# A change to a kernel

A Trainium2 kernel in raw Bass. Each change is traced through the code before it is run; then its result is given, and at the end why.

## The inputs

From the reference program:

~~~python
kernel_name = 'mk_conv_preact_d2_conv_nchw256_r2_78ec61'
_drawn_inputs = setup_inputs
def setup_inputs(seed: int=0):
    np.random.seed(seed)
    _w = jnp.asarray
    def _rec_inputs():
        import jax
        import jax.numpy as jnp
        _gk = jax.random.key(seed)
        x = -0.0003929 + 0.9999 * jax.random.normal(jax.random.fold_in(_gk, 1), (16, 128, 32, 32), jnp.float32)
        return x
    x = _rec_inputs()
    def _L0_conv_setup():
        import math
        import jax, jax.numpy as jnp
        from jax import lax
        import numpy as np
        DN = ('NCHW', 'OIHW', 'NCHW')
        key = jax.random.key(seed)
        k0, k1, k2, k3, k4, k5 = jax.random.split(key, 6)
        n, c, h, w = (16, 128, 32, 32)
        x = jax.random.normal(k0, (n, c, h, w), jnp.float32)
        b1 = math.sqrt(3.0 / h)
        p1 = jax.random.uniform(k1, (h, c // 8), jnp.float32, -b1, b1)
        p3 = jax.random.normal(k2, (c, 1, 9, 9), jnp.float32) * 0.05
        p4 = jax.random.normal(k3, (c, 4, 5, 1), jnp.float32) * 0.05
        b5 = math.sqrt(3.0 / (c * w // 8))
        p5 = jax.random.uniform(k4, (c // 8, w, 1, 3 * c), jnp.float32, -b5, b5)
        p6 = jax.random.normal(k5, (c, 1, 1, 3), jnp.float32) * 0.3
        return {'x': x, 'p1': p1, 'p3': p3, 'p4': p4, 'p5': p5, 'p6': p6}
    _L0_conv_all = _L0_conv_setup()
    _L0_conv_in = {k: v for k, v in _L0_conv_all.items() if k in ('p1', 'p3', 'p4', 'p5', 'p6')}
    del _L0_conv_all
    def _L1_conv_setup():
        import jax, jax.numpy as jnp
        import numpy as np
        BN_EPS = 1e-05
        def _haar_details(x):
            B, C, H, W = x.shape
            xb = x.reshape(B, C, H // 2, 2, W // 2, 2)
            p = xb[:, :, :, 0, :, 0]
            q = xb[:, :, :, 0, :, 1]
            r = xb[:, :, :, 1, :, 0]
            s = xb[:, :, :, 1, :, 1]
            cH = (p + q - r - s) * 0.5
            cV = (p - q + r - s) * 0.5
            cD = (p - q - r + s) * 0.5
            return (cH, cV, cD)
        key = jax.random.key(seed)
        k1, k2 = jax.random.split(key)
        B, C, H, W = (8, 128, 64, 64)
        x = jax.random.normal(k1, (B, C, H, W), dtype=jnp.float32)
        conv_w = jax.random.normal(k2, (C, 4 * C), dtype=jnp.float32) * (1.0 / np.sqrt(4 * C))
        gamma = jnp.ones((C,), dtype=jnp.float32)
        beta = jnp.zeros((C,), dtype=jnp.float32)
        return {'x': x, 'conv_w': conv_w, 'gamma': gamma, 'beta': beta}
    _L1_conv_all = _L1_conv_setup()
    _L1_conv_in = {k: v for k, v in _L1_conv_all.items() if k in ('conv_w', 'gamma', 'beta')}
    del _L1_conv_all
    return {'x': x, 'L0_conv_p1': _L0_conv_in['p1'], 'L0_conv_p3': _L0_conv_in['p3'], 'L0_conv_p4': _L0_conv_in['p4'], 'L0_conv_p5': _L0_conv_in['p5'], 'L0_conv_p6': _L0_conv_in['p6'], 'L1_conv_conv_w': _L1_conv_in['conv_w'], 'L1_conv_gamma': _L1_conv_in['gamma'], 'L1_conv_beta': _L1_conv_in['beta']}
def setup_inputs(seed=0):
    import zlib
    import numpy as np
    out = dict(_drawn_inputs(seed))
    spreads = {'L1_conv_gamma': (1.0, 0.2), 'L1_conv_beta': (0.0, 0.1)}
    factors = {}
    for name, (base, spread) in spreads.items():
        noise = np.random.default_rng([zlib.crc32(name.encode()), seed]).standard_normal(out[name].shape)
        drawn = base * np.exp(spread * noise) if base else spread * noise
        out[name] = jnp.asarray(drawn.astype(out[name].dtype))
    for name, factor in factors.items():
        out[name] = (out[name] * factor).astype(out[name].dtype)
    return out
~~~

## The kernel

This version passes the check below. Parts that the changes do not touch are left out, as marked.

~~~python
import concourse.bass as bass
from concourse import mybir
from contextlib import ExitStack
F32 = mybir.dt.float32
F32R = mybir.dt.float32r
ALU = mybir.AluOpType
ACT = mybir.ActivationFunctionType
N, C, H, W = 16, 128, 32, 32
HW = H * W
CI = 4
G = C // CI
E = 16
KD, KX, K4 = 9, 9, 5
NF = 3 * C
J = W // 2
JP = J + 2
NO = N + 1
TAPS = 5
NB, GB = 4, 8
JC, JL = 4, 4
GN_EPS = 1e-5
BN_EPS = 1e-5
HALF = HW // 2
ZP = J + 2
WARM, WARM_LAST = 13, 3
PIECES = [(0, slice(0, HALF)), (0, slice(HALF, HW))] + [(n, slice(0, HW)) for n in range(1, N)]
STORES = [(0, 1), (1, 2)] + [(n, n + 2) for n in range(2, N, 2)]
LATE = 6
XR = 3
WR, SR = 4, 3
WCOLS = TAPS * C + C
LATE_STATS = (2, 1, 2, 1, 2, 1, 2, 1)
AGGR_AT, ST1_AT, GST_AT = 8, 12, 15
P5_RAW_CONV, P5_AT = 7, 15
D_AT = (11, 19, 27)
RELOAD_IN_B = 4
def build(nc, x, p1_blk_in, taps_in, p5_in, p6, w_in, gamma, beta, out):
    ctx = ExitStack()
    with ctx:
        def sem(name):
            return ctx.enter_context(nc.semaphore(name))
        base = -(-nc.sbuf_base // 32) * 32
        whole = ctx.enter_context(nc.sbuf_tensor("whole", [128, (nc.sbuf_top - base) // 4 - 8], F32))
        cursor = [base]
        def put(name, shape, dtype=F32):
            t = nc.alloc_sbuf_tensor_at(name, [128] + list(shape), dtype, offset=cursor[0])
            n = 4
            for k in shape:
                n *= k
            cursor[0] += -(-n // 32) * 32
            return t
# ... lines 52 to 57 left out
        sty = put("sty", [N, 12])
# ... lines 59 to 61 left out
        rs1 = put("rs1", [3, N])
        st2 = put("st2", [2, 12])
        mv2 = put("mv2", [2, 2])
        gs2 = put("gs2", [2, 2])
        rs2 = put("rs2", [2, 5])
        fin = put("fin", [8])
        minus_half = put("minus_half", [1])
# ... lines 69 to 72 left out
        cursor[0] = region_t
        p5_hi = put("p5_hi", [JC, NF], F32R)
        p5_lo = put("p5_lo", [JC, NF], F32R)
# ... lines 76 to 78 left out
        cursor[0] = at_x
# ... lines 80 to 82 left out
        def groups_below(end):
            return -(-(end - region_t) // one_group)
        p5_groups = groups_below(end_raw)
        x_groups = [groups_below(at_x + 4 * HW * 2 * (k + 1)) for k in range(N // 2)]
        cursor[0] = end_t
        d_split = put("d_split", [NO, 2, JC, C], F32R)
        end_d = cursor[0]
        cursor[0] = end_t
        y_sb = put("y_sb", [N, HW])
        assert cursor[0] <= end_d
        cursor[0] = end_t
# ... lines 94 to 99 left out
        cursor[0] = end_d
        s_f = put("s_f", [WR, WCOLS])
        at_s = cursor[0]
        s_hi = put("s_hi", [SR, WCOLS], F32R)
        s_lo = put("s_lo", [SR, WCOLS], F32R)
        at_t3 = cursor[0]
# ... lines 106 to 108 left out
        t4_out = put("t4_out", [2, JL, JC, GB, NO])
        at_d = cursor[0]
        d_sb = put("d_sb", [JC, CI, GB, NO])
# ... lines 112 to 116 left out
        cursor[0] = end_d
# ... lines 118 to 122 left out
        cursor[0] = at_s
        t6_hi = put("t6_hi", [3, C], F32R)
        t6_lo = put("t6_lo", [3, C], F32R)
        u_sb = put("u_sb", [2, NF])
        q6 = put("q6", [NF])
        zh = put("zh", [2, ZP, W])
        assert cursor[0] <= at_t3
        cursor[0] = at_t3
        g1_first = put("g1_first", [HW])
        assert cursor[0] <= at_t4
        cursor[0] = at_t4
        g2_hi = put("g2_hi", [HW], F32R)
        g2_lo = put("g2_lo", [HW], F32R)
        w_hi = put("w_hi", [5, C], F32R)
        w_lo = put("w_lo", [5, C], F32R)
        assert cursor[0] <= at_d
        cursor[0] = at_d
# ... lines 140 to 142 left out
        bank = [ctx.enter_context(nc.psum_tensor(f"bank{i}", [128, 512], F32)) for i in range(4)]
        wide = [ctx.enter_context(nc.psum_tensor(f"wide{i}", [128, 1024], F32)) for i in range(2)]
        ps_t1 = bank
        ps_t3 = [wide[0][:, 0:J * NO], wide[0][:, 512:512 + J * NO]]
        ps_t4 = [wide[1][:, 0:J * NO], wide[1][:, 512:512 + J * NO]]
        ps_t5, ps_t6, ps_z, ps_st = bank
        ps_o, ps_y = wide
        names = ("const ones pads zeros w_raw p5_raw p6_in p1_in xa x_used t1_mm t1_hi t1_f t1_lo "
                 "w_det w_f w_hi w_lo s_hi s_lo conv t3_hi t3_lo t4_mm t4_ev d_hi d_lo p5_hi p5_lo u_part "
                 "st1 gst_mm gst gst_q rs1 t5 u_act u t6_mm t6_hi t6_lo g1_f g1_hi g1_lo o_half o_mm x1 "
                 "st2 st2_mm st2_v st2_r g2_hi g2_f g2_lo z_mm z_ev zh y_mm y_rd y sty "
                 "fin_s fin_q fin relu res dve pool stored").split()
        s = {n: sem("s_" + n) for n in names}
        x_in = [sem(f"s_x_in{k}") for k in range(N // 2)]
        x_in_first = sem("s_x_in_first")
        d_in = [sem(f"s_d_in{b}") for b in range(NB)]
        s_in = [sem(f"s_s_in{r}") for r in range(WR)]
        def chained(eng, name):
            count = [0]
            def link(ins):
                count[0] += 1
                ins.then_inc(s[name], 1)
                eng.wait_ge(s[name], count[0])
            return link
        def columns_apart(v):
            return v.rearrange("p (r j b) -> p r b j", j=J, b=2)
        def g1_f(n):
            return y_sb[:, n, :] if n else g1_first[:, :]
        def rows_of(v):
            return v.rearrange("p (r b j) -> p r b j", j=J, b=2)
        def split_product(ps, w, m, start, stop):
            nc.tensor.matmul(ps, w[0], m[0], start=start, stop=False)
            nc.tensor.matmul(ps, w[0], m[1], start=False, stop=False)
            return nc.tensor.matmul(ps, w[1], m[0], start=False, stop=stop)
        def t5_bank(k):
            return (ps_t5, ps_z, ps_st)[k] if k < 3 else ps_t5
        def split_views(b, jc):
            def pick(part):
                v = d_split[:, :, part, jc, 4 * GB * b:4 * GB * b + 4 * GB]
                return v.rearrange("p n (g co) -> p n co g", co=CI)
            return d_sb[:, jc].rearrange("p co g n -> p n co g"), pick(0), pick(1)
        block = ctx.enter_context(nc.Block())
        def reload_x(eng, k):
            eng.dma_start(x_sb[:, 2 * k:2 * k + 2, :],
                          x[2 * k:2 * k + 2].rearrange("n c h w -> c n (h w)")).then_inc(x_in[k], 16)
        def load_x(eng, dst, n0, n1, done):
            for ci in (0, 2, 1, 3):
                eng.dma_start(dst[G * ci:G * ci + G],
                              x[n0:n1].rearrange("n (g c) h w -> c g n (h w)", c=CI)[ci]).then_inc(done, 16)
        def load_taps(eng, g):
            eng.dma_start(s_f[:, g % WR, :], taps_in[g]).then_inc(s_in[g % WR], 16)
        def shuffle(eng, b):
            for jl in range(JL):
                for co in range(CI):
                    eng.dma_start(
                        d_sb[32 * jl:32 * jl + 32, :, co, :, :].rearrange("p j g n -> p j (g n)"),
                        t4_out[32 * co:32 * co + 32, b % 2, jl].rearrange("p j g n -> p j (g n)")
                        ).then_inc(d_in[b], 16)
        @block.sync
        def _(sp):
            load_x(sp, x_slot[0][:, 0:1, :], 0, 1, x_in_first)
            sp.dma_start(p1_blk[:, :], p1_blk_in).then_inc(s["p1_in"], 16)
            load_x(sp, x_slot[0][:, 1:2, :], 1, 2, x_in[0])
            for k in range(1, N // 2):
                if k >= XR:
                    sp.wait_ge(s["x_used"], 4 * (k - XR + 1))
                load_x(sp, x_slot[k % XR][:, :, :], 2 * k, 2 * k + 2, x_in[k])
                if k == 3:
                    sp.dma_start(p6_sb[:, :], p6.rearrange("c a b d -> c (a b d)")).then_inc(s["p6_in"], 16)
                    sp.dma_start(gb[:, 0:1], gamma.rearrange("(c a) -> c a", a=1),
                                 allow_slow_non_contiguous=True).then_inc(s["p6_in"], 16)
                    sp.dma_start(gb[:, 1:2], beta.rearrange("(c a) -> c a", a=1),
                                 allow_slow_non_contiguous=True).then_inc(s["p6_in"], 16)
                elif k >= N // 2 - 3:
                    load_taps(sp, k - (N // 2 - 3))
            def shuffle_batch(b):
                sp.wait_ge(s["t4_ev"], GB * (b + 1))
                if b == 0:
                    sp.wait_ge(s["x_used"], 2 * N)
                else:
                    sp.wait_ge(s["d_lo"], b)
                shuffle(sp, b)
            for g in range(3, G):
                if g >= WR:
                    sp.wait_ge(s["s_lo"], g - WR + 1)
                load_taps(sp, g)
                if g == P5_RAW_CONV + WR + 1:
                    sp.wait_ge(s["conv"], p5_groups)
                    sp.dma_start(p5_raw[:, :, :], p5_in).then_inc(s["p5_raw"], 16)
                for k in range(RELOAD_IN_B):
                    if g == max(x_groups[k], P5_AT + JC + 2) + WR + k:
                        sp.wait_ge(s["conv"], x_groups[k])
                        sp.wait_ge(s["p5_lo"], JC)
                        reload_x(sp, k)
                for b in range(NB - 1):
                    if g == GB * (b + 1) + 1 + WR:
                        shuffle_batch(b)
            shuffle_batch(NB - 1)
            sp.wait_ge(s["d_lo"], NB)
            sp.dma_start(w_raw[:, :, :], w_in).then_inc(s["w_raw"], 16)
            for k in range(RELOAD_IN_B, N // 2):
                reload_x(sp, k)
            for n, end in STORES:
                sp.wait_ge(s["res"], end + 1)
                sp.dma_start(out[n:end].rearrange("n c h w -> c n (h w)"),
                             x_sb[:, n:end, :]).then_inc(s["stored"], 16)
            sp.wait_ge(s["stored"], 16 * len(STORES))
        @block.gpsimd
        def _(pool):
# ... lines 252 to 271 left out
            def t1_low(i):
                at = (i - 1) % NO
                pool.wait_ge(s["t1_f"], i + 1)
                pool.tensor_tensor(t1[:, :, 1, 2:2 + J, at].rearrange("p g j -> p j g"), t1_f[i % 2][:, :, :],
                                   t1[:, :, 0, 2:2 + J, at].bitcast(F32).rearrange("p g j -> p j g"),
                                   ALU.subtract).then_inc(s["t1_lo"], 1)
            for i in range(NO):
                t1_low(i)
            pool.wait_ge(s["gst"], 1)
            pool.tensor_tensor(rs1[:, 1, :], rs1[:, 0, :], minus_half[:, :].broadcast_to([128, N]),
                               ALU.pow).then_inc(s["gst_q"], 1)
            pool.wait_ge(s["s_lo"], G)
            for t in (g1_hi, g1_lo):
                v = t[:, :].bitcast(F32).rearrange("p (i w) -> p i w", w=W)
                pool.memset(v[:, 0:H + 2:H + 1, :], 0.0).then_inc(s["zeros"], 1)
            def w_forms():
                pool.wait_ge(s["w_det"], 1)
                w1, w2, w3, minus_w1 = (w_det[:, k, :] for k in range(4))
                pool.tensor_tensor(w_f[:, 1, :], w2, w3, ALU.add)
                link(pool.tensor_tensor(w_f[:, 3, :], w2, w3, ALU.subtract))
                pool.tensor_tensor(w_f[:, 2, :], w1, w_f[:, 1, :], ALU.subtract)
                link(pool.tensor_tensor(w_f[:, 4, :], minus_w1, w_f[:, 3, :], ALU.subtract))
                pool.tensor_tensor(w_f[:, 1, :], w1, w_f[:, 1, :], ALU.add)
                pool.tensor_tensor(w_f[:, 3, :], minus_w1, w_f[:, 3, :], ALU.add).then_inc(s["w_f"], 1)
            def g1_low(n):
                pool.wait_ge(s["g1_hi"], n + 1)
                pool.tensor_tensor(g1_lo[:, W:W + HW], y_sb[:, n, :], g1_hi[:, W:W + HW].bitcast(F32),
                                   ALU.subtract).then_inc(s["g1_lo"], 1)
            def norm_factors(n):
                b = n % 2
                mean, m2, var, rstd, bias = gs2[:, b, 0:1], *(rs2[:, b, i:i + 1] for i in (0, 1, 3, 4))
                pool.wait_ge(s["st2_v"], n + 1)
                link(pool.tensor_tensor(m2, mean, mean, ALU.mult))
                link(pool.tensor_tensor(var, gs2[:, b, 1:2], m2, ALU.subtract))
                link(pool.tensor_scalar(var, var, 0.0, GN_EPS, ALU.max, ALU.add))
                link(pool.tensor_tensor(rstd, var, minus_half[:, :], ALU.pow))
                pool.tensor_scalar(bias, mean, -1.0, rstd, ALU.mult, ALU.mult).then_inc(s["st2_r"], 1)
            def z_columns(n):
                pool.wait_ge(s["z_ev"], n + 1)
                if n >= 2:
                    pool.wait_ge(s["y"], n - 1)
                rows = zh[:, n % 2, 1:J + 1, :].rearrange("p i (b j) -> p i b j", b=2)
                pool.tensor_tensor(rows[:, :, 0, :], z3[:, n % 2], zp[:, :, 0:J], ALU.add)
                link(pool.tensor_tensor(rows[:, :, 1, :], z3[:, n % 2], zp[:, :, 2:ZP], ALU.add))
                pool.tensor_copy(zh[:, n % 2, 0:ZP:ZP - 1, :],
                                 zh[:, n % 2, 1:J + 1:J - 1, :]).then_inc(s["zh"], 1)
            def g2_low(n):
                pool.wait_ge(s["g2_f"], n + 1)
                pool.tensor_tensor(g2_lo[:, :], y_sb[:, n, :], g2_hi[:, :].bitcast(F32),
                                   ALU.subtract).then_inc(s["g2_lo"], 1)
            for t in range(N + 2):
                if 1 <= t < N:
# ... lines 324 to 332 left out
                if t == 1:
                    pool.wait_ge(s["w_hi"], 1)
                    pool.tensor_tensor(w_lo[:, :, :], w_f[:, :, :], w_hi[:, :, :].bitcast(F32),
                                       ALU.subtract).then_inc(s["w_lo"], 1)
            pool.wait_ge(s["fin_s"], 1)
            pool.tensor_tensor(fin[:, 4:5], fin[:, 2:3], minus_half[:, :], ALU.pow).then_inc(s["fin_q"], 1)
        @block.scalar
        def _(act):
            def t1_high(i):
                ps = ps_t1[i % 4][:, :].rearrange("p (j g) -> p j g", g=G)
                act.wait_ge(s["t1_mm"], i + 1)
                act.copy(t1[:, :, 0, 2:2 + J, (i - 1) % NO].rearrange("p g j -> p j g"), ps).then_inc(s["t1_hi"], 1)
                if i >= 2:
                    act.wait_ge(s["t1_lo"], i - 1)
                act.copy(t1_f[i % 2][:, :, :], ps).then_inc(s["t1_f"], 1)
            def split_high(g):
                act.wait_ge(s_in[g % WR], 16 * (g // WR + 1))
                if g >= SR:
                    act.wait_ge(s["t4_mm"], g - SR + 1)
                act.copy(s_hi[:, g % SR, :], s_f[:, g % WR, :]).then_inc(s["s_hi"], 1)
            for i in range(NO):
                t1_high(i)
            def t4_evacuate(g):
                b = g // GB
                act.wait_ge(s["t4_mm"], g + 1)
                if g == GB:
                    act.wait_ge(s["x_used"], 2 * N)
                if b >= 2 and g % GB == 0:
                    act.wait_ge(d_in[b - 2], 16 * JL * CI)
                act.copy(t4_out[:, b % 2, :, :, g % GB, :].rearrange("p jl jc n -> p jc jl n"),
                         ps_t4[g % 2].rearrange("p (jc jl n) -> p jc jl n", jc=JC, jl=JL)).then_inc(s["t4_ev"], 1)
            def d_high(b, jc):
                act.wait_ge(d_in[b], 16 * JL * CI)
                if b == 0 and jc == 0:
                    act.wait_ge(s["x_used"], 2 * N)
                src, hi, _ = split_views(b, jc)
                act.copy(hi, src).then_inc(s["d_hi"], 1)
            split_high(0)
            for g in range(G):
                if g + 1 < G:
                    split_high(g + 1)
                act.wait_ge(s["conv"], g + 1)
                if g >= 2:
                    act.wait_ge(s["t4_mm"], g - 1)
                act.copy(t3_hi[:, g % 2, :], ps_t3[g % 2]).then_inc(s["t3_hi"], 1)
                if g >= 1:
                    t4_evacuate(g - 1)
                if P5_AT <= g < P5_AT + JC:
                    jc = g - P5_AT
                    act.wait_ge(s["p5_raw"], 16)
                    act.copy(p5_hi[:, jc, :], p5_raw[:, jc, :]).then_inc(s["p5_hi"], 1)
                for b in range(NB - 1):
                    if D_AT[b] <= g < D_AT[b] + JC:
                        d_high(b, g - D_AT[b])
            t4_evacuate(G - 1)
            for jc in range(JC):
                d_high(NB - 1, jc)
            def middle_of_u(k):
                act.wait_ge(s["t5"], k + 1)
                if k >= 3:
                    act.wait_ge(s["t6_mm"], k - 2)
                scale = p6_sb[:, 1:2] if k == 0 else a6[:, 1, k - 1:k]
                dst = q6[:, :] if k == 0 else u_sb[:, k % 2, :]
                act.activation(dst, t5_bank(k)[:, 0:NF], ACT.Identity, scale=scale).then_inc(s["u_act"], 1)
            def g1_full(n):
                act.wait_ge(x_in[n // 2], 16 * CI + 16)
                if n >= 1:
                    act.wait_ge(s["t5"], n + 2)
                act.activation(g1_f(n), x_sb[:, n, :], ACT.Identity, bias=rs1[:, 2, n:n + 1],
                               scale=rs1[:, 1, n:n + 1]).then_inc(s["g1_f"], 1)
            def g1_high(n):
                act.wait_ge(s["g1_f"], n + 1)
                if n >= 1:
                    act.wait_ge(s["o_mm"], n)
                act.copy(g1_hi[:, W:W + HW], g1_f(n)).then_inc(s["g1_hi"], 1)
            def t6_high(n):
                act.wait_ge(s["t6_mm"], n + 1)
                if n >= 1:
                    act.wait_ge(s["o_mm"], n)
                act.copy(t6_hi[:, :, :], ps_t6[:, 0:NF].rearrange("p (k c) -> p k c", k=3)).then_inc(s["t6_hi"], 1)
            def averages(n):
                act.wait_ge(s["st2_mm"], n + 1)
                act.copy(gs2[:, n % 2, :], ps_st[:, 0:2]).then_inc(s["st2_v"], 1)
            def z_evacuate(n):
                z = ps_z[:, 0:J * J].rearrange("p (i j) -> p i j", i=J)
                act.wait_ge(s["z_mm"], n + 1)
                if n >= 1:
                    act.wait_ge(s["zh"], n)
                act.copy(zp[:, :, 1:J + 1], z)
                act.copy(zp[:, :, 0:ZP:ZP - 1], z[:, :, 0:J:J - 1])
                act.mul(z3[:, n % 2], z, 3.0).then_inc(s["z_ev"], 1)
            def g2_full_and_high(n):
                act.wait_ge(s["st2_r"], n + 1)
                act.wait_ge(s["g1_lo"], n + 1)
                norm = dict(bias=rs2[:, n % 2, 4:5], scale=rs2[:, n % 2, 3:4])
                if n >= 1:
                    act.wait_ge(s["y_mm"], n)
                pixels = columns_apart(x_sb[:, n, :])
                act.activation(rows_of(g2_hi[:, :]), pixels, ACT.Identity, **norm).then_inc(s["g2_hi"], 1)
                act.activation(rows_of(y_sb[:, n, :]), pixels, ACT.Identity, **norm).then_inc(s["g2_f"], 1)
            act.wait_ge(s["rs1"], 1)
            act.wait_ge(s["p5_lo"], JC)
            g1_full(0)
            middle_of_u(0)
            middle_of_u(1)
            act.wait_ge(s["s_lo"], G)
            g1_high(0)
            for t in range(N + 2):
                if 1 <= t < N:
                    g1_high(t)
                if t < N:
                    t6_high(t)
                if t + 2 <= N:
                    middle_of_u(t + 2)
                if 1 <= t <= N:
                    averages(t - 1)
                if t >= 2:
                    z_evacuate(t - 2)
                if 1 <= t <= N:
                    g2_full_and_high(t - 1)
                if t == 0:
                    act.wait_ge(s["w_raw"], 16)
# ... lines 455 to 457 left out
                elif t == 1:
                    act.wait_ge(s["w_f"], 1)
                    act.copy(w_hi[:, :, :], w_f[:, :, :]).then_inc(s["w_hi"], 1)
                if t + 1 < N:
                    g1_full(t + 1)
# ... lines 463 to 467 left out
        def _(pe):
            def t1_product(i):
                if i >= 1:
                    pe.wait_ge(s["xa"], i)
                if i >= 4:
                    pe.wait_ge(s["t1_f"], i - 3)
                for v in range(2):
                    rhs = xa[:, (i - 1) % 2, v:W:2, :] if i >= 1 else ones_row[:, :]
                    mm = pe.matmul(ps_t1[i % 4][64 * v:64 * v + 64, :], p1_blk[:, :], rhs, start=True, stop=True)
                mm.then_inc(s["t1_mm"], 1)
# ... lines 478 to 481 left out
            def t4_product(g):
                pe.wait_ge(s["t3_lo"], g + 1)
                if g >= 2:
                    pe.wait_ge(s["t4_ev"], g - 1)
                w4 = slice(TAPS * C, WCOLS)
                split_product(ps_t4[g % 2], (s_hi[:, g % SR, w4], s_lo[:, g % SR, w4]),
                              (t3_hi[:, g % 2, :], t3_lo[:, g % 2, :]), True, True).then_inc(s["t4_mm"], 1)
            pe.wait_ge(s["t1_hi"], NO)
            pe.wait_ge(s["pads"], 1)
            for g in range(G):
# ... lines 492 to 494 left out
                for weights, part, first in ((s_hi, 0, True), (s_hi, 1, False), (s_lo, 0, False)):
                    if weights is s_lo:
                        pe.wait_ge(s["s_lo"], g + 1)
                    elif part and g == 0:
                        pe.wait_ge(s["t1_lo"], NO)
                    for t in range(TAPS):
                        mm = pe.matmul(ps_t3[g % 2], weights[:, g % SR, 128 * t:128 * t + 128],
# ... lines 502 to 514 left out
            def t5_product(k):
                if k >= 3:
                    pe.wait_ge(s["u"], k)
                else:
                    pe.wait_ge(s["p5_lo"], JC)
                    pe.wait_ge(s["d_lo"], NB)
                n = (k - 1) % NO
                for jc in range(JC):
                    mm = split_product(t5_bank(k)[:, 0:NF], (d_split[:, n, 0, jc, :], d_split[:, n, 1, jc, :]),
                                       (p5_hi[:, jc, :], p5_lo[:, jc, :]), jc == 0, jc == JC - 1)
                mm.then_inc(s["t5"], 1)
            def keep_clock(products, bank):
                for i in range(products):
                    pe.matmul(bank[:, 0:NF], g_mean[:, :, :].rearrange("p a b -> p (a b)"), x_sb[:, 0, 0:NF],
                              start=True, stop=True)
# ... lines 530 to 544 left out
            def t6_transpose(n):
                pe.wait_ge(s["u"], n + 2)
                if n >= 1:
                    pe.wait_ge(s["t6_lo"], n)
                for k in range(3):
                    mm = pe.transpose(ps_t6[:, C * k:C * k + C], u_sb[:, (n + 1) % 2, C * k:C * k + C], ident[:, :])
                mm.then_inc(s["t6_mm"], 1)
            def group_average(n):
                pe.wait_ge(s["st2"], n + 1)
                if n >= 1:
                    pe.wait_ge(s["st2_v"], n)
                pe.matmul(ps_st[:, 0:2], g_mean[:, :, :].rearrange("p a b -> p (a b)"), mv2[:, n % 2, :],
                          start=True, stop=True).then_inc(s["st2_mm"], 1)
# ... lines 558 to 573 left out
            def y_product(n):
                if n >= 1:
                    pe.wait_ge(s["y_rd"], n)
                for hh in range(2):
                    q = slice(HALF * hh, HALF * hh + HALF)
                    mm = split_product(ps_y[:, q], (w_hi[:, 0, :], w_lo[:, 0, :]), (g2_hi[:, q], g2_lo[:, q]),
                                       True, True)
                mm.then_inc(s["y_mm"], 1)
# ... lines 582 to 603 left out
        def _(dve):
            link = chained(dve, "dve")
            def x_statistics(n, hh):
                dve.bn_stats(st1[:, n, 6 * hh:6 * hh + 6],
                             x_slot[n // 2 % XR][:, n % 2, HALF * hh:HALF * hh + HALF]).then_inc(s["x_used"], 1)
            for n in range(N):
                if n == 0:
                    dve.wait_ge(x_in_first, 16 * CI)
                elif n == 1 or n % 2 == 0:
                    dve.wait_ge(x_in[n // 2], 16 * CI)
                if n >= 2:
                    dve.wait_ge(s["t1_mm"], n)
# ... lines 616 to 620 left out
            def split_low(g):
                dve.wait_ge(s["s_hi"], g + 1)
                dve.tensor_tensor(s_lo[:, g % SR, :], s_f[:, g % WR, :], s_hi[:, g % SR, :].bitcast(F32),
                                  ALU.subtract).then_inc(s["s_lo"], 1)
            def d_low(b, jc):
                dve.wait_ge(s["d_hi"], JC * b + jc + 1)
                src, hi, lo = split_views(b, jc)
                ins = dve.tensor_tensor(lo, src, hi.bitcast(F32), ALU.subtract)
                if jc == JC - 1:
                    ins.then_inc(s["d_lo"], 1)
            split_low(0)
            for g in range(G):
# ... lines 633 to 635 left out
                dve.tensor_tensor(t3_lo[:, g % 2, :], ps_t3[g % 2], t3_hi[:, g % 2, :].bitcast(F32),
                                  ALU.subtract).then_inc(s["t3_lo"], 1)
                if g < len(LATE_STATS):
                    done = sum(LATE_STATS[:g])
                    for i in range(done, done + LATE_STATS[g]):
                        x_statistics(N - LATE + i // 2, i % 2)
                elif AGGR_AT <= g < AGGR_AT + 4:
                    if g == AGGR_AT:
                        dve.wait_ge(s["x_used"], 2 * N)
                    for n in range(4 * (g - AGGR_AT), 4 * (g - AGGR_AT) + 4):
                        ins = dve.bn_aggr(mv1[:, n, :], st1[:, n, :])
                    link(ins)
                elif g == ST1_AT:
                    link(dve.tensor_tensor(rs1[:, 0, :], mv1[:, :, 0], mv1[:, :, 0], ALU.mult))
                    dve.tensor_tensor(mv1[:, :, 1], mv1[:, :, 1], rs1[:, 0, :], ALU.add).then_inc(s["st1"], 1)
                elif g == GST_AT:
                    dve.wait_ge(s["gst_mm"], 1)
                    link(dve.tensor_copy(gs1[:, :, :].rearrange("p n a -> p (n a)"), ps_st[:, 0:2 * N]))
                    link(dve.tensor_tensor(rs1[:, 0, :], gs1[:, :, 0], gs1[:, :, 0], ALU.mult))
                    link(dve.tensor_tensor(rs1[:, 0, :], gs1[:, :, 1], rs1[:, 0, :], ALU.subtract))
                    dve.tensor_scalar(rs1[:, 0, :], rs1[:, 0, :], 0.0, GN_EPS, ALU.max, ALU.add).then_inc(s["gst"], 1)
                elif g == GST_AT + 2:
                    dve.wait_ge(s["gst_q"], 1)
                    link(dve.scalar_tensor_tensor(rs1[:, 2, :], gs1[:, :, 0], -1.0, rs1[:, 1, :], ALU.mult, ALU.mult))
                    dve.wait_ge(s["p6_in"], 16 * 3)
                    link(dve.tensor_scalar(p6_sb[:, :], p6_sb[:, :], float(NF) ** -0.5, None, ALU.mult))
                    for d in range(3):
                        last = dve.tensor_scalar(a6[:, d, :], rs1[:, 1, :], p6_sb[:, d:d + 1], None, ALU.mult)
                    last.then_inc(s["rs1"], 1)
                if P5_AT + 1 <= g < P5_AT + 1 + JC:
                    jc = g - P5_AT - 1
                    dve.wait_ge(s["p5_hi"], jc + 1)
                    dve.tensor_tensor(p5_lo[:, jc, :], p5_raw[:, jc, :], p5_hi[:, jc, :].bitcast(F32),
                                      ALU.subtract).then_inc(s["p5_lo"], 1)
                for b in range(NB - 1):
                    if D_AT[b] + 1 <= g < D_AT[b] + 1 + JC:
                        d_low(b, g - D_AT[b] - 1)
            for jc in range(JC):
                d_low(NB - 1, jc)
            def u_views(k):
                dst = q6[:, :] if k == 0 else u_sb[:, k % 2, :]
                return dst, *(p6_sb[:, d:d + 1] if k == 0 else a6[:, d, k - 1:k] for d in (0, 2))
            def u_previous(k):
                dst, tap, _ = u_views(k)
                dve.wait_ge(s["u_act"], k + 1)
                for to, n, frm in ((C, 2 * C, 0), (1, C - 1, 2 * C)):
                    ins = dve.scalar_tensor_tensor(dst[:, to:to + n], t5_bank(k)[:, frm:frm + n], tap,
                                                   dst[:, to:to + n], ALU.mult, ALU.add)
                ins.then_inc(s["u_part"], 1)
            def u_next(k):
                dst, _, tap = u_views(k)
                dve.wait_ge(s["u_part"], max(1, 2 * k))
                for to, n, frm in ((0, 2 * C, C), (2 * C, C - 1, 1)):
                    ins = dve.scalar_tensor_tensor(dst[:, to:to + n], t5_bank(k)[:, frm:frm + n], tap,
                                                   dst[:, to:to + n], ALU.mult, ALU.add)
                ins.then_inc(s["u_part"] if k else s["u"], 1)
            def u_mean(k):
                dst, _, _ = u_views(k)
                dve.wait_ge(s["u_part"], 2 * k + 1)
                if k == 1:
                    dve.wait_ge(s["u"], 1)
                dve.scalar_tensor_tensor(dst, q6[:, :], rs1[:, 2, k - 1:k], dst, ALU.mult, ALU.add
                                         ).then_inc(s["u"], 1)
            def x1_add(n, hh):
                sl = slice(HALF * hh, HALF * hh + HALF)
                dve.wait_ge(s["g1_f"], n + 1)
                dve.wait_ge(s["o_mm"] if hh else s["o_half"], n + 1)
                dve.tensor_tensor(x_sb[:, n, sl], x_sb[:, n, sl], ps_o[:, sl], ALU.add).then_inc(s["x1"], 1)
            def x1_statistics(n):
                b = n % 2
                for hh in range(2):
                    dve.wait_ge(s["x1"], 2 * n + hh + 1)
                    ins = dve.bn_stats(st2[:, b, 6 * hh:6 * hh + 6], x_sb[:, n, HALF * hh:HALF * hh + HALF])
                link(ins)
                link(dve.bn_aggr(mv2[:, b, :], st2[:, b, :]))
                dve.tensor_scalar(mv2[:, b, 1:2], mv2[:, b, 0:1], mv2[:, b, 0:1], mv2[:, b, 1:2],
                                  ALU.mult, ALU.add).then_inc(s["st2"], 1)
            def t6_low(n):
                dve.wait_ge(s["t6_hi"], n + 1)
                dve.tensor_tensor(t6_lo[:, :, :], ps_t6[:, 0:NF].rearrange("p (k c) -> p k c", k=3),
                                  t6_hi[:, :, :].bitcast(F32), ALU.subtract).then_inc(s["t6_lo"], 1)
            def y_views(n):
                return (v.rearrange("p (i a w) -> p a i w", a=2, w=W) for v in (y_sb[:, n, :], ps_y[:, :]))
            def y_neighbours(n):
                yr, pr = y_views(n)
                dve.wait_ge(s["zh"], n + 1)
                dve.wait_ge(s["y_mm"], n + 1)
                for a in range(2):
                    ins = dve.tensor_tensor(yr[:, a], pr[:, a], zh[:, n % 2, 2 * a:2 * a + J, :], ALU.add)
                ins.then_inc(s["y_rd"], 1)
            def y_own(n):
                yr, _ = y_views(n)
                dve.wait_ge(s["y_rd"], n + 1)
                for a in range(2):
                    ins = dve.scalar_tensor_tensor(yr[:, a], zh[:, n % 2, 1:J + 1, :], 3.0, yr[:, a],
                                                   ALU.mult, ALU.add)
                ins.then_inc(s["y"], 1)
            def y_statistics(n, hh):
                dve.wait_ge(s["y"], n + 1)
                dve.bn_stats(sty[:, n, 6 * hh:6 * hh + 6],
                             y_sb[:, n, HALF * hh:HALF * hh + HALF]).then_inc(s["sty"], 1)
            def g1_low_first():
                dve.wait_ge(s["g1_hi"], 1)
                dve.tensor_tensor(g1_lo[:, W:W + HW], g1_f(0), g1_hi[:, W:W + HW].bitcast(F32),
                                  ALU.subtract).then_inc(s["g1_lo"], 1)
            def g2_low_last():
                dve.wait_ge(s["g2_f"], N)
                dve.tensor_tensor(g2_lo[:, :], y_sb[:, N - 1, :], g2_hi[:, :].bitcast(F32),
                                  ALU.subtract).then_inc(s["g2_lo"], 1)
            u_previous(0)
            u_next(0)
# ... lines 747 to 750 left out
            for t in range(N + 3):
# ... lines 752 to 756 left out
                    y_neighbours(t - 3)
                if 1 <= t <= N:
                    x1_add(t - 1, 1)
                    x1_statistics(t - 1)
                if t < N:
                    t6_low(t)
                y, u = t - 3, t + 2
                if u <= N:
                    u_previous(u)
                if y >= 0:
                    y_own(y)
                if u <= N:
                    u_next(u)
# ... lines 770 to 773 left out
                if y >= 0:
                    y_statistics(y, 1)
            dve.wait_ge(s["sty"], 2 * N)
            link(dve.bn_aggr(fin[:, 1:3], sty[:, :, :].rearrange("p n a -> p (n a)")))
            dve.tensor_scalar(fin[:, 2:3], fin[:, 2:3], 0.0, BN_EPS, ALU.max, ALU.add).then_inc(s["fin_s"], 1)
            dve.wait_ge(s["fin_q"], 1)
            link(dve.tensor_tensor(fin[:, 5:6], fin[:, 4:5], gb[:, 0:1], ALU.mult))
            link(dve.tensor_tensor(fin[:, 7:8], fin[:, 1:2], fin[:, 5:6], ALU.mult))
            dve.tensor_tensor(fin[:, 6:7], gb[:, 1:2], fin[:, 7:8], ALU.subtract).then_inc(s["fin"], 1)
            for i, (n, sl) in enumerate(PIECES):
                dve.wait_ge(s["relu"], i + 1)
                pixels = columns_apart(x_sb[:, n, sl])
                dve.tensor_tensor(pixels, pixels, rows_of(y_sb[:, n, sl]), ALU.add).then_inc(s["res"], 1)
def taps_layout(p3, p4):
    import numpy as np
# ... lines 789 to 805 left out
def kernel(x, L0_conv_p1, L0_conv_p3, L0_conv_p4, L0_conv_p5, L0_conv_p6, L1_conv_conv_w, L1_conv_gamma,
# ... lines 807 to 825 left out
    args = [nc.dram_tensor(k, v.shape, mybir.dt.from_np(v.dtype), kind="ExternalInput").ap()
            for k, v in arrays.items()]
    out = nc.dram_tensor("out", (N, C, H, W), F32, kind="ExternalOutput").ap()
# ... lines 829 to 832 left out
~~~

## The check

Each version is built for the chip and then run in the instruction-level simulator with its race detector on. The run must end, and the outputs must be finite and agree with the reference within bounds. A version can fail by a data race, a semaphore race, a deadlock, NaN or inf, wrong values, a read of memory that it has not written, or a refusal by the build. The simulator fills memory that was never written with NaN and refuses most reads of bytes that still belong to an earlier tile. The race detector takes semaphore waits and drains, with what follows from them, as order. Queue order serves between TensorE's matmuls and transposes, except in the row-tile case below; on another engine it does not order a compute instruction's write after an earlier compute instruction's read, whatever the distance. It also counts as data races, when nothing orders them, two engines on one PSUM bank and 32-partition quadrant, reads included; two matmuls from different row tiles of one tiling mode into one bank and quadrant; and two Pool instructions in which different Q7 cores both read or both write the same 16 partitions, the cores being counted from each operand's start partition. A wait on an engine's compute instruction covers its earlier compute instructions. Most reads of SBUF or PSUM bytes last written under another tensor's name are refused, padding included.

## Change 1, to the kernel above

~~~diff
--- before.py
+++ after.py
@@ -32,8 +32,7 @@
 LATE_STATS = (2, 1, 2, 1, 2, 1, 2, 1)
 AGGR_AT, ST1_AT, GST_AT = 8, 12, 15
 P5_RAW_CONV, P5_AT = 7, 15
-D_AT = (11, 19, 27)
-RELOAD_IN_B = 4
+D_AT = (14, 22, 29)
 def build(nc, x, p1_blk_in, taps_in, p5_in, p6, w_in, gamma, beta, out):
     ctx = ExitStack()
     with ctx:
@@ -127,6 +126,9 @@
         q6 = put("q6", [NF])
         zh = put("zh", [2, ZP, W])
         assert cursor[0] <= at_t3
+        cursor[0] = at_s
+        d_last = put("d_last", [JC, CI, GB, NO])
+        assert cursor[0] <= at_t3
         cursor[0] = at_t3
         g1_first = put("g1_first", [HW])
         assert cursor[0] <= at_t4
@@ -150,12 +152,13 @@
         names = ("const ones pads zeros w_raw p5_raw p6_in p1_in xa x_used t1_mm t1_hi t1_f t1_lo "
                  "w_det w_f w_hi w_lo s_hi s_lo conv t3_hi t3_lo t4_mm t4_ev d_hi d_lo p5_hi p5_lo u_part "
                  "st1 gst_mm gst gst_q rs1 t5 u_act u t6_mm t6_hi t6_lo g1_f g1_hi g1_lo o_half o_mm x1 "
-                 "st2 st2_mm st2_v st2_r g2_hi g2_f g2_lo z_mm z_ev zh y_mm y_rd y sty "
+                 "st2 st2_mm st2_v st2_e st2_r g2_hi g2_f g2_lo z_mm z_ev zh y_mm y_rd y sty "
                  "fin_s fin_q fin relu res dve pool stored").split()
         s = {n: sem("s_" + n) for n in names}
         x_in = [sem(f"s_x_in{k}") for k in range(N // 2)]
         x_in_first = sem("s_x_in_first")
         d_in = [sem(f"s_d_in{b}") for b in range(NB)]
+        d_in_pool = [sem(f"s_d_in_pool{b}") for b in range(NB)]
         s_in = [sem(f"s_s_in{r}") for r in range(WR)]
         def chained(eng, name):
             count = [0]
@@ -176,11 +179,13 @@
             return nc.tensor.matmul(ps, w[1], m[0], start=False, stop=stop)
         def t5_bank(k):
             return (ps_t5, ps_z, ps_st)[k] if k < 3 else ps_t5
+        def d_of(b):
+            return d_sb if b < NB - 1 else d_last
         def split_views(b, jc):
             def pick(part):
                 v = d_split[:, :, part, jc, 4 * GB * b:4 * GB * b + 4 * GB]
                 return v.rearrange("p n (g co) -> p n co g", co=CI)
-            return d_sb[:, jc].rearrange("p co g n -> p n co g"), pick(0), pick(1)
+            return d_of(b)[:, jc].rearrange("p co g n -> p n co g"), pick(0), pick(1)
         block = ctx.enter_context(nc.Block())
         def reload_x(eng, k):
             eng.dma_start(x_sb[:, 2 * k:2 * k + 2, :],
@@ -191,13 +196,24 @@
                               x[n0:n1].rearrange("n (g c) h w -> c g n (h w)", c=CI)[ci]).then_inc(done, 16)
         def load_taps(eng, g):
             eng.dma_start(s_f[:, g % WR, :], taps_in[g]).then_inc(s_in[g % WR], 16)
-        def shuffle(eng, b):
-            for jl in range(JL):
-                for co in range(CI):
-                    eng.dma_start(
-                        d_sb[32 * jl:32 * jl + 32, :, co, :, :].rearrange("p j g n -> p j (g n)"),
-                        t4_out[32 * co:32 * co + 32, b % 2, jl].rearrange("p j g n -> p j (g n)")
-                        ).then_inc(d_in[b], 16)
+        blocks = [(jl, co) for jl in range(JL) for co in range(CI)]
+        def wait_d(eng, b):
+            by_pool = 8 if b < NB - 1 else 5
+            eng.wait_ge(d_in[b], 16 * (JL * CI - by_pool))
+            eng.wait_ge(d_in_pool[b], 16 * by_pool)
+        def shuffle(eng, b, some, done):
+            for jl, co in some:
+                eng.dma_start(
+                    d_of(b)[32 * jl:32 * jl + 32, :, co, :, :].rearrange("p j g n -> p j (g n)"),
+                    t4_out[32 * co:32 * co + 32, b % 2, jl].rearrange("p j g n -> p j (g n)")
+                    ).then_inc(done, 16)
+        def shuffle_when_ready(eng, b, some, done):
+            eng.wait_ge(s["t4_ev"], GB * (b + 1))
+            if b == 0:
+                eng.wait_ge(s["x_used"], 2 * N)
+            elif b < NB - 1:
+                eng.wait_ge(s["d_lo"], b)
+            shuffle(eng, b, some, done)
         @block.sync
         def _(sp):
             load_x(sp, x_slot[0][:, 0:1, :], 0, 1, x_in_first)
@@ -213,34 +229,22 @@
                                  allow_slow_non_contiguous=True).then_inc(s["p6_in"], 16)
                     sp.dma_start(gb[:, 1:2], beta.rearrange("(c a) -> c a", a=1),
                                  allow_slow_non_contiguous=True).then_inc(s["p6_in"], 16)
-                elif k >= N // 2 - 3:
-                    load_taps(sp, k - (N // 2 - 3))
-            def shuffle_batch(b):
-                sp.wait_ge(s["t4_ev"], GB * (b + 1))
+            for b in range(NB):
+                shuffle_when_ready(sp, b, blocks[:8] if b < NB - 1 else blocks[:6], d_in[b])
                 if b == 0:
-                    sp.wait_ge(s["x_used"], 2 * N)
-                else:
-                    sp.wait_ge(s["d_lo"], b)
-                shuffle(sp, b)
-            for g in range(3, G):
-                if g >= WR:
-                    sp.wait_ge(s["s_lo"], g - WR + 1)
-                load_taps(sp, g)
-                if g == P5_RAW_CONV + WR + 1:
                     sp.wait_ge(s["conv"], p5_groups)
                     sp.dma_start(p5_raw[:, :, :], p5_in).then_inc(s["p5_raw"], 16)
-                for k in range(RELOAD_IN_B):
-                    if g == max(x_groups[k], P5_AT + JC + 2) + WR + k:
+                elif b == 1:
+                    sp.wait_ge(s["p5_lo"], JC)
+                    for k in range(2):
                         sp.wait_ge(s["conv"], x_groups[k])
-                        sp.wait_ge(s["p5_lo"], JC)
                         reload_x(sp, k)
-                for b in range(NB - 1):
-                    if g == GB * (b + 1) + 1 + WR:
-                        shuffle_batch(b)
-            shuffle_batch(NB - 1)
+            sp.wait_ge(s["conv"], G)
+            for k in range(2, 4):
+                reload_x(sp, k)
             sp.wait_ge(s["d_lo"], NB)
             sp.dma_start(w_raw[:, :, :], w_in).then_inc(s["w_raw"], 16)
-            for k in range(RELOAD_IN_B, N // 2):
+            for k in range(4, N // 2):
                 reload_x(sp, k)
             for n, end in STORES:
                 sp.wait_ge(s["res"], end + 1)
@@ -277,9 +281,19 @@
                                    ALU.subtract).then_inc(s["t1_lo"], 1)
             for i in range(NO):
                 t1_low(i)
-            pool.wait_ge(s["gst"], 1)
-            pool.tensor_tensor(rs1[:, 1, :], rs1[:, 0, :], minus_half[:, :].broadcast_to([128, N]),
-                               ALU.pow).then_inc(s["gst_q"], 1)
+                if i >= NO - 1 - WR and i < NO - 1:
+                    load_taps(pool, i - (NO - 1 - WR))
+            for g in range(WR, G):
+                pool.wait_ge(s["s_lo"], g - WR + 1)
+                load_taps(pool, g)
+                for b in range(NB - 1):
+                    if g == GB * (b + 1) + WR + 1:
+                        shuffle_when_ready(pool, b, blocks[8:], d_in_pool[b])
+                if g == GST_AT + WR + 1:
+                    pool.wait_ge(s["gst"], 1)
+                    pool.tensor_tensor(rs1[:, 1, :], rs1[:, 0, :], minus_half[:, :].broadcast_to([128, N]),
+                                       ALU.pow).then_inc(s["gst_q"], 1)
+            shuffle_when_ready(pool, NB - 1, blocks[6:11], d_in_pool[NB - 1])
             pool.wait_ge(s["s_lo"], G)
             for t in (g1_hi, g1_lo):
                 v = t[:, :].bitcast(F32).rearrange("p (i w) -> p i w", w=W)
@@ -299,11 +313,8 @@
                                    ALU.subtract).then_inc(s["g1_lo"], 1)
             def norm_factors(n):
                 b = n % 2
-                mean, m2, var, rstd, bias = gs2[:, b, 0:1], *(rs2[:, b, i:i + 1] for i in (0, 1, 3, 4))
-                pool.wait_ge(s["st2_v"], n + 1)
-                link(pool.tensor_tensor(m2, mean, mean, ALU.mult))
-                link(pool.tensor_tensor(var, gs2[:, b, 1:2], m2, ALU.subtract))
-                link(pool.tensor_scalar(var, var, 0.0, GN_EPS, ALU.max, ALU.add))
+                mean, var, rstd, bias = gs2[:, b, 0:1], *(rs2[:, b, i:i + 1] for i in (1, 3, 4))
+                pool.wait_ge(s["st2_e"], n + 1)
                 link(pool.tensor_tensor(rstd, var, minus_half[:, :], ALU.pow))
                 pool.tensor_scalar(bias, mean, -1.0, rstd, ALU.mult, ALU.mult).then_inc(s["st2_r"], 1)
             def z_columns(n):
@@ -351,6 +362,8 @@
                     act.wait_ge(s["t4_mm"], g - SR + 1)
                 act.copy(s_hi[:, g % SR, :], s_f[:, g % WR, :]).then_inc(s["s_hi"], 1)
             for i in range(NO):
+                if i == NO - 1:
+                    split_high(0)
                 t1_high(i)
             def t4_evacuate(g):
                 b = g // GB
@@ -358,16 +371,15 @@
                 if g == GB:
                     act.wait_ge(s["x_used"], 2 * N)
                 if b >= 2 and g % GB == 0:
-                    act.wait_ge(d_in[b - 2], 16 * JL * CI)
+                    wait_d(act, b - 2)
                 act.copy(t4_out[:, b % 2, :, :, g % GB, :].rearrange("p jl jc n -> p jc jl n"),
                          ps_t4[g % 2].rearrange("p (jc jl n) -> p jc jl n", jc=JC, jl=JL)).then_inc(s["t4_ev"], 1)
             def d_high(b, jc):
-                act.wait_ge(d_in[b], 16 * JL * CI)
+                wait_d(act, b)
                 if b == 0 and jc == 0:
                     act.wait_ge(s["x_used"], 2 * N)
                 src, hi, _ = split_views(b, jc)
                 act.copy(hi, src).then_inc(s["d_hi"], 1)
-            split_high(0)
             for g in range(G):
                 if g + 1 < G:
                     split_high(g + 1)
@@ -385,6 +397,9 @@
                     if D_AT[b] <= g < D_AT[b] + JC:
                         d_high(b, g - D_AT[b])
             t4_evacuate(G - 1)
+            shuffle_when_ready(act, NB - 1, blocks[11:], d_in[NB - 1])
+            for jc in range(G - D_AT[NB - 2], JC):
+                d_high(NB - 2, jc)
             for jc in range(JC):
                 d_high(NB - 1, jc)
             def middle_of_u(k):
@@ -410,9 +425,6 @@
                 if n >= 1:
                     act.wait_ge(s["o_mm"], n)
                 act.copy(t6_hi[:, :, :], ps_t6[:, 0:NF].rearrange("p (k c) -> p k c", k=3)).then_inc(s["t6_hi"], 1)
-            def averages(n):
-                act.wait_ge(s["st2_mm"], n + 1)
-                act.copy(gs2[:, n % 2, :], ps_st[:, 0:2]).then_inc(s["st2_v"], 1)
             def z_evacuate(n):
                 z = ps_z[:, 0:J * J].rearrange("p (i j) -> p i j", i=J)
                 act.wait_ge(s["z_mm"], n + 1)
@@ -444,8 +456,6 @@
                     t6_high(t)
                 if t + 2 <= N:
                     middle_of_u(t + 2)
-                if 1 <= t <= N:
-                    averages(t - 1)
                 if t >= 2:
                     z_evacuate(t - 2)
                 if 1 <= t <= N:
@@ -654,7 +664,7 @@
                     link(dve.tensor_tensor(rs1[:, 0, :], gs1[:, :, 0], gs1[:, :, 0], ALU.mult))
                     link(dve.tensor_tensor(rs1[:, 0, :], gs1[:, :, 1], rs1[:, 0, :], ALU.subtract))
                     dve.tensor_scalar(rs1[:, 0, :], rs1[:, 0, :], 0.0, GN_EPS, ALU.max, ALU.add).then_inc(s["gst"], 1)
-                elif g == GST_AT + 2:
+                elif g == GST_AT + 4:
                     dve.wait_ge(s["gst_q"], 1)
                     link(dve.scalar_tensor_tensor(rs1[:, 2, :], gs1[:, :, 0], -1.0, rs1[:, 1, :], ALU.mult, ALU.mult))
                     dve.wait_ge(s["p6_in"], 16 * 3)
@@ -670,6 +680,8 @@
                 for b in range(NB - 1):
                     if D_AT[b] + 1 <= g < D_AT[b] + 1 + JC:
                         d_low(b, g - D_AT[b] - 1)
+            for jc in range(G - D_AT[NB - 2] - 1, JC):
+                d_low(NB - 2, jc)
             for jc in range(JC):
                 d_low(NB - 1, jc)
             def u_views(k):
@@ -710,6 +722,16 @@
                 link(dve.bn_aggr(mv2[:, b, :], st2[:, b, :]))
                 dve.tensor_scalar(mv2[:, b, 1:2], mv2[:, b, 0:1], mv2[:, b, 0:1], mv2[:, b, 1:2],
                                   ALU.mult, ALU.add).then_inc(s["st2"], 1)
+            def norm_factors(n):
+                b = n % 2
+                mean, square, minus_var, var = (v[:, b, i:i + 1] for v in (gs2, rs2) for i in range(2))
+                dve.wait_ge(s["st2_mm"], n + 1)
+                ins = dve.tensor_copy(gs2[:, b, :], ps_st[:, 0:2])
+                ins.then_inc(s["st2_v"], 1)
+                dve.wait_ge(s["st2_v"], n + 1)
+                link(dve.tensor_scalar(minus_var, mean, mean, square, ALU.mult, ALU.subtract))
+                link(dve.tensor_scalar(minus_var, minus_var, -1.0, 0.0, ALU.mult, ALU.max))
+                dve.tensor_scalar(var, minus_var, GN_EPS, None, ALU.add).then_inc(s["st2_e"], 1)
             def t6_low(n):
                 dve.wait_ge(s["t6_hi"], n + 1)
                 dve.tensor_tensor(t6_lo[:, :, :], ps_t6[:, 0:NF].rearrange("p (k c) -> p k c", k=3),
@@ -760,6 +782,8 @@
                     x1_statistics(t - 1)
                 if t < N:
                     t6_low(t)
+                if 1 <= t <= N:
+                    norm_factors(t - 1)
                 y, u = t - 3, t + 2
                 if u <= N:
                     u_previous(u)
~~~

### Trace

1. Hunks in order.
 - `D_AT` becomes (14, 22, 29), and `RELOAD_IN_B` goes.
 - `d_last` is placed at `at_s`, over `s_hi`.
 - New semaphores are `st2_e` and `d_in_pool[0..3]`.
 - `d_of`, `blocks`, `wait_d` and `shuffle_when_ready` are added, and `shuffle` is rewritten.
 - SP loses the taps and gets shorter shuffles and a new order for the p5 and x reloads.
 - Pool takes the taps, some shuffle blocks and a moved `gst` power. Its `norm_factors` shrinks.
 - ACT does `split_high(0)` before `t1_high(16)`, takes 5 shuffle blocks and loses `averages`.
 - DVE reads `rs1` inputs at g=19, has a tail of `d_low(2, ...)` and gains `norm_factors`.

2. Space of `d_last`: 4·4·8·17·4 = 8704 B. `s_hi` is 3·768·4 = 9216 B and `s_lo` the same, so `d_last` lies inside `s_hi`. Later tenants are `t6_hi` (0–1536), `t6_lo` (to 3072), `u_sb` (to 6144), `q6` (to 7680) and `zh` (to 12288).

3. Can the last shuffle overwrite `s_hi` while it is in use? It waits `t4_ev >= 32`. That follows `t4_mm` 32, the last PE reader, and PE waited `s_lo >= 32`, so the DVE readers are done. It drops the `d_lo` wait for b=3, but its destination is not `d_sb`. Its source, `t4_out[:, 1]`, is complete at `t4_ev` 32.

4. Is `d_last` fully written before it is read? `blocks` has 16 pairs; SP sends 0–5, Pool 6–10, ACT 11–15. `d_in[3]` gets (6+5)·16 = 176, and `wait_d` asks 16·(16−5) = 176 and 80 on `d_in_pool[3]`. For b<3 it is 8 and 8, both 128. Every wait asks the whole total, so no partial sum can meet it, although SP and ACT share `d_in[3]`. The 16 blocks cover all partitions and all `co`.

5. Can `q6`, `u_sb` or `t6_hi` overwrite `d_last` too soon? ACT's first write, `middle_of_u(0)`, waits `t5 >= 1`; PE's `t5_product` waits `d_lo >= 4`, raised by the last `d_low(3, 3)`. That follows `d_hi`, so both readers precede. `zh` comes later still.

6. Taps on Pool. In the `t1_low` loop i=12..15 loads taps 0..3. Then g=4..31 waits `s_lo >= g-3`: for g=4 `s_lo` 1, for g=31 `s_lo` 28, which is the release of tap g−4 in the same slot. ACT's read precedes via `s_hi`. One load per `s_in[r]` is in flight. SP no longer touches `s_in`, so the counts 16·(g//4+1) hold.

7. Does `split_high(0)` before `t1_high(16)` lock up? It needs tap 0, issued after `t1_low(12)`, which needs `t1_f >= 13`, already done by ACT. No cycle. Could the bytes of `s_hi` slot 0 still be in use by `xa` for product 16? The earlier order waited `t1_mm` 17 first. The layout of `xa`, `t1_f` and `x_slot` is in lines left out, so this stays undecided; the printed order alone shows no overlap.

8. Pool's stops between taps. At g=13 it waits `t4_ev >= 8` and `x_used` 32. ACT raises `t4_ev` 8 in its trip 8, needing taps up to 9, and DVE reaches `x_used` 32 in trip 7. At g=21 it waits `d_lo >= 1`, raised in DVE trip 18, needing about tap 19; 21 are out. At g=29 it waits `d_lo >= 2`, from DVE trip 26, needing tap 27; 29 are out. Closed.

9. The `gst` power: at Pool g=20, after tap 20. DVE raises `gst` in trip 15 and waits `gst_q` in trip 19, whose split needs tap 20 at most. The tap goes out before Pool waits. `rs1[:, 2]` and `a6` are first used after the loop through `rs1`.

10. ACT waits inside the loop. Trip 14: `d_high(0,0)` needs shuffle 0, whose conditions are trips 7 and 8. Trip 17: `t4_evacuate(16)` waits `wait_d(0)`, satisfied. Trip 22 needs shuffle 1 (`t4_ev` 16, `d_lo` 1 at trip 18). Trip 29 first does `split_high(30)`: Pool sends tap 30 after shuffle 2, which hangs only on trip 26. No circle.

11. SP. After shuffle 0 it waits `conv >= p5_groups`, then loads `p5_raw` for ACT trip 15. After shuffle 1 it waits `p5_lo` 4 (DVE trip 19) and conv, then reloads x 0 and 1. Shuffle 2 and ACT trip 29 do not feed those. Reloads 2 and 3 wait `conv >= 32`, stronger than before, and come after the `p5_lo` wait on the same queue. `w_raw` keeps its `d_lo >= 4`.

12. Tail counts: ACT does b=2, jc 0..2 in trips 29..31 and jc 3 after; DVE does jc 0, 1 in trips 30, 31 and jc 2, 3 after. `d_hi` stays in the order 4b+jc, and `d_lo` gets one per batch.

13. `norm_factors` on DVE. The generator gives `gs2[0]`, `gs2[1]`, `rs2[0]`, `rs2[1]`. The steps are mean·mean − square, then times −1 and max 0, then plus eps: the same variance. The [128, 1] scalar operands are legal for VectorE. The copy has `st2_v` incremented and waited on, and the next two are linked. The Trainium skill says that the pipeline flush does not make a same-engine read after write safe; these waits do. One PSUM input only.

14. Reuse of `gs2[b]` and `rs2[b, 1]` at n+2: Pool read them before `st2_r` n+1, then ACT's `g2` and PE's `y_mm` n+1 follow. DVE waits `y_mm >= n+1` in `y_neighbours(n)` at t=n+3, ahead of `norm_factors(n+2)` in the same trip. Bank `ps_st`: the next PE write still waits `st2_v >= n`, now after the DVE read.

15. Can DVE deadlock at `st2_mm >= t` in trip t? Its own `st2` t and `t6_lo` t+1 precede it. Among what it withholds are `u` t+3 and `y` t−2. A cycle through `u` needs PE to wait on `u >= t+3` before `group_average(t-1)`; `t5_product(t+2)` and `t6_transpose(t)` need only `u >= t+2`. PE's issue order is left out. Pool's `z_columns(t-2)` needs `y >= t-3`, already given. No cycle shows.

16. Weighing: the riskiest new access is the write of `d_last` over `s_hi`, closed by `eng.wait_ge(s["t4_ev"], GB * (b + 1))` and, at the far end, by `pe.wait_ge(s["d_lo"], NB)`. The open points are the earlier `split_high(0)` against unseen layout and PE's unseen order. Nothing printed fails, so a pass is forecast.

Verdict before the run: it passes the check (chance of passing: 77 in 100).

### Result

The version passed the check. It also gave the right result on a Trainium2 chip.

## Why change 1 passed

A near version deadlocked:

~~~text
DeadlockException: Deadlock detected!
simulate(): machine quiescent with 41 timeline(s) still parked — deadlock:
  core 0 I-191: parked on SemWait { wait: SyncWait { sync_type: semaphore, id: 126, ant_name: Some("s_d_lo"), wait_mode: sem_ge_imm, wait_value: Some(3), wait_reg: None }, receive_overhead_ns: 0 }
  core 0 I-2207: parked on SemWait { wait: SyncWait { sync_type: semaphore, id: 126, ant_name: Some("s_d_lo"), wait_mode: sem_ge_imm, wait_value: Some(4), wait_reg: None }, receive_overhead_ns: 29 }
[cut]
~~~

From that version to this one:

~~~diff
--- before.py
+++ after.py
@@ -127,4 +127,7 @@
         zh = put("zh", [2, ZP, W])
         assert cursor[0] <= at_t3
+        cursor[0] = at_s
+        d_last = put("d_last", [JC, CI, GB, NO])
+        assert cursor[0] <= at_t3
         cursor[0] = at_t3
         g1_first = put("g1_first", [HW])
@@ -177,9 +180,11 @@
         def t5_bank(k):
             return (ps_t5, ps_z, ps_st)[k] if k < 3 else ps_t5
+        def d_of(b):
+            return d_sb if b < NB - 1 else d_last
         def split_views(b, jc):
             def pick(part):
                 v = d_split[:, :, part, jc, 4 * GB * b:4 * GB * b + 4 * GB]
                 return v.rearrange("p n (g co) -> p n co g", co=CI)
-            return d_sb[:, jc].rearrange("p co g n -> p n co g"), pick(0), pick(1)
+            return d_of(b)[:, jc].rearrange("p co g n -> p n co g"), pick(0), pick(1)
         block = ctx.enter_context(nc.Block())
         def reload_x(eng, k):
@@ -200,5 +205,5 @@
             for jl, co in some:
                 eng.dma_start(
-                    d_sb[32 * jl:32 * jl + 32, :, co, :, :].rearrange("p j g n -> p j (g n)"),
+                    d_of(b)[32 * jl:32 * jl + 32, :, co, :, :].rearrange("p j g n -> p j (g n)"),
                     t4_out[32 * co:32 * co + 32, b % 2, jl].rearrange("p j g n -> p j (g n)")
                     ).then_inc(done, 16)
@@ -207,5 +212,5 @@
             if b == 0:
                 eng.wait_ge(s["x_used"], 2 * N)
-            else:
+            elif b < NB - 1:
                 eng.wait_ge(s["d_lo"], b)
             shuffle(eng, b, some, done)
~~~

The place most easily broken is the ACT queue after its loop. There `shuffle_when_ready(act, NB - 1, blocks[11:], d_in[NB - 1])` stands before `d_high(NB - 2, jc)` for jc 3, because `D_AT` 29 leaves room for only jc 0 to 2 in trips 29 to 31.

`d_lo` reaches 3 only in `d_low(2, 3)`, which waits `d_hi` 12, and the twelfth `d_hi` is that later ACT copy. In the near version `else:` made batch 3 wait `d_lo >= 3`, so ACT waited for its own later instruction. The parked wait for 3 is likely one of the batch 3 shuffle waits. The one for 4 is likely PE's in `t5_product`, since SP's wait for 4 follows its own shuffle wait. The message does not name the engines.

`elif b < NB - 1:` removes that wait. It may go because `d_last` is not `d_sb`, which jc 3 of batch 2 is still read from. `d_last` covers 8704 of the 9216 bytes of `s_hi`, whose readers are finished at `t4_ev` 32, and `pe.wait_ge(s["d_lo"], NB)` holds off `q6`, `u_sb` and `t6_hi`. The deciding rule comes from the code: an in-order queue may not wait for something its own later instruction must produce.

The trace in hindsight. The forecast was right. Step 3 decided the memory side: the dropped `d_lo` wait is safe because the destination "is not d_sb" and `t4_ev` 32 covers the readers of `s_hi`. Step 12 had the tail counts, jc 3 on ACT after the loop, but did not set them beside the shuffle ahead of it, so why that wait had to go was not reached. Steps 7 and 15 rested on left-out lines, the layout under `s_hi` and PE's issue order; the simulator pass and the right result on the chip showed no fault from either.

To carry over. When a queue both issues a copy and later feeds the semaphore that the copy's wait counts, check which comes first on that queue. If the wait is dropped by moving the destination, check the readers of the new bytes and what holds off their next owner.
